# A change to a kernel

A Trainium2 kernel in raw Bass. Each change is traced through the code before it is run; then its result is given, and at the end why.

## The inputs

The reference program's inputs, by name, type and shape:

~~~text
x: float32 [4, 512, 512]
ctx_2048: float32 [4, 512, 512]
L0_attn_W_qkv: float32 [512, 1536]
L0_attn_W_out: float32 [512, 512]
L0_attn_b_out: float32 [512]
L0_xattn_Wq: float32 [512, 512]
L0_xattn_Wk: float32 [512, 512]
L0_xattn_Wv: float32 [512, 512]
L0_ffn_router_weight: float32 [512, 64]
L0_ffn_gate_proj: float32 [64, 512, 192]
L0_ffn_up_proj: float32 [64, 512, 192]
L0_ffn_down_proj: float32 [64, 192, 512]
~~~

## The kernel

This version passes the check below. Parts that the changes do not touch are left out, as marked.

~~~python
from contextlib import ExitStack
import concourse.bass as bass
from concourse import mybir
F32 = mybir.dt.float32
F32R = mybir.dt.float32r
BF16 = mybir.dt.bfloat16
I32 = mybir.dt.int32
U32 = mybir.dt.uint32
ALU = mybir.AluOpType
ACT = mybir.ActivationFunctionType
AX = mybir.AxisListType
P = 128
B, S, D = 4, 512, 512
T = S // P
NT = B * T
C = D // P
H1, D1 = 16, 32
H2, D2 = 32, 16
E, I, TOPK = 64, 192, 8
CAP = 256
CT = CAP // P
LN_EPS, RMS_EPS = 1e-5, 1e-6
MASKED = -1e30
START = 1
K_IDENT, K_TRI, K_MASK, K_ROPE = 0, 128, 256, 256 + 3 * 256
K_IOTA = K_ROPE + 4 * T * D1
K_TOK = K_IOTA + E
K_COLS = K_TOK + NT
class Phase:
    def __init__(self, nc, ctx, tag):
        self.nc, self.ctx, self.tag, self.sems = nc, ctx, tag, []
    def sb(self, name, shape, dt=F32):
        return self.ctx.enter_context(self.nc.sbuf_tensor(f"{self.tag}_{name}", shape, dt))
    def ps(self, name, shape, dt=F32):
        return self.ctx.enter_context(self.nc.psum_tensor(f"{self.tag}_{name}", shape, dt))
    def sem(self, name):
        self.sems.append(self.ctx.enter_context(self.nc.semaphore(f"{self.tag}_{name}")))
        return self.sems[-1]
    def main_block(self):
        self.ctx.callback(self.clear)
        return self.ctx.enter_context(self.nc.Block())
    def clear(self):
        with self.nc.Block() as block:
            @block.sync
# ... lines 45 to 55 stand in the diff
        m = Phase(nc, ctx, "sa")
        ident = m.sb("ident", [P, P])
        identb = m.sb("identb", [P, P], BF16)
        maskf = m.sb("maskf", [P, 3, 2 * P])
        mask = m.sb("mask", [P, 3, 2 * P], BF16)
        rope = m.sb("rope", [P, 4, T, D1])
        bias = m.sb("bias", [P, D])
        wh = m.sb("wh", [P, C, 3, D], F32R)
        wl = m.sb("wl", [P, C, 3, D], F32R)
        oh = m.sb("oh", [P, C, D], F32R)
        ol = m.sb("ol", [P, C, D], F32R)
        raw = m.sb("raw", [P, 2, 3 * D])
        ld_x = [m.sem(f"ld_x{t}") for t in range(T)]
        st_x = [m.sem(f"st_x{t}") for t in range(T)]
        (init, s_gate, s_bst, s_mv, s_ve, s_rs, s_xn, s_xT, s_xh, s_xl, s_q, s_k, s_v, s_t, s_r, s_hi, s_lo, s_vv, s_trA, s_trD,
         s_evA, s_evD, s_mx, s_ri, s_pn, s_oh, s_ol, s_op, s_x1, s_x1b) = [m.sem(n) for n in (
             "init gate bst mv ve rs xn xT xh xl q k v t r hi lo vv trA trD "
             "evA evD mx ri pn oh ol op x1 x1b").split()]
        s_sc = [m.sem(f"sc{i}") for i in range(2)]
        s_ex = [m.sem(f"ex{i}") for i in range(2)]
        s_pv = [m.sem(f"pv{i}") for i in range(2)]
        counters = [s_gate, s_bst, s_mv, s_ve, s_rs, s_xn, s_xT, s_xh, s_xl, s_q, s_k, s_v, s_t, s_r, s_hi, s_lo,
                    s_vv, s_trA, s_trD, s_evA, s_evD, s_mx, s_ri, s_pn, s_oh, s_ol, s_op, s_x1, s_x1b]
        counters += st_x + s_sc + s_ex + s_pv
        with ExitStack() as c2, nc.Block() as block:
            s = Phase(nc, c2, "sw")
            s_c, s_cb = s.sem("const"), s.sem("cast")
            s_w = [s.sem(f"raw{i}") for i in range(2)]
            w_hi, w_lo = s.sem("hi"), s.sem("lo")
            c2.callback(s.clear)
            @block.sync
            def _(sp):
                for counter in counters:
                    sp.sem_inc(counter, START)
                sp.dma_start(ident[:], consts[:, K_IDENT:K_IDENT + P]).then_inc(s_c, 16)
                sp.dma_start(maskf[:].rearrange("p a b -> p (a b)"), consts[:, K_MASK:K_MASK + 768]).then_inc(s_c, 16)
                sp.dma_start(rope[:].rearrange("p a b c -> p (a b c)"),
                             consts[:, K_ROPE:K_ROPE + 4 * T * D1]).then_inc(s_c, 16)
                sp.dma_start(bias[:], b_out.rearrange("(a n) -> a n", a=1).to_broadcast([P, D])).then_inc(s_c, 16)
                for c in range(2 * C):
                    if c >= 2:
                        sp.wait_ge(w_lo, c - 1)
                    if c < C:
                        sp.dma_start(raw[:, c % 2, :], w_qkv[c * P:(c + 1) * P, :]).then_inc(s_w[c % 2], 16)
                    else:
                        sp.dma_start(raw[:, c % 2, 0:D], w_out[(c - C) * P:(c - C + 1) * P, :]).then_inc(s_w[c % 2], 16)
                sp.wait_ge(s_c, 64)
            def parts(c):
                if c < C:
                    return raw[:, c % 2, :].rearrange("p (f t) -> p t f", t=3), wh[:, c], wl[:, c]
                return raw[:, c % 2, 0:D], oh[:, c - C], ol[:, c - C]
            @block.scalar
            def _(act):
                for c in range(2 * C):
                    src, hi, lo = parts(c)
                    act.wait_ge(s_w[c % 2], 16 * (c // 2 + 1))
                    act.activation(hi, src, ACT.Copy).then_inc(w_hi, 1)
            @block.vector
            def _(dve):
                dve.wait_ge(s_c, 64)
                dve.tensor_copy(identb[:], ident[:]).then_inc(s_cb, 1)
                dve.tensor_copy(mask[:], maskf[:]).then_inc(s_cb, 1)
                for c in range(2 * C):
                    src, hi, lo = parts(c)
                    dve.wait_ge(w_hi, c + 1)
                    dve.tensor_tensor(lo, src, hi.bitcast(F32), ALU.subtract).then_inc(w_lo, 1)
        xs = m.sb("x", [P, T, D])
        st6 = m.sb("st6", [P, T, 6])
        mv = m.sb("mv", [P, T, 2])
        ve = m.sb("ve", [P, T])
        half = m.sb("half", [P, 1])
        eps = m.sb("eps", [P, 1])
        gate = m.sb("gate", [P, 1])
        rstd = m.sb("rstd", [P, T])
        xn = m.sb("xn", [P, D])
        xh = m.sb("xh", [P, C, P], F32R)
        xl = m.sb("xl", [P, C, P], F32R)
        t1 = m.sb("t1", [P, 2, D])
        t2 = m.sb("t2", [P, 2, D])
        rot = m.sb("rot", [P, 2, D])
# ... lines 136 to 150 left out
        class Steps:
            def body(self, b):
                for step in (self.norm, self.q, self.k, self.v):
                    step(b, 0)
                for t in range(T):
                    ahead = t + 1 < T
                    if ahead:
# ... lines 158 to 160 left out
                    if ahead:
                        self.q(b, t + 1)
                    self.group(b, t, 1)
                    if ahead:
                        self.k(b, t + 1)
                    self.group(b, t, 2)
                    if ahead:
# ... lines 168 to 228 left out
        def _(act):
            class Work(Steps):
                def norm(self, b, t):
# ... lines 232 to 234 left out
                    act.activation(xh[:], b0[:], ACT.Copy).then_inc(s_xh, 1)
                def q(self, b, t):
# ... lines 237 to 239 left out
                    act.activation(stack[:, 0, :, 0:2 * D1].rearrange("p h (r d) -> p h r d", r=2),
                                   rot[:, 0].rearrange("p (h d) -> p h d", h=H1).unsqueeze(2).to_broadcast([P, H1, 2, D1]),
                                   ACT.Copy).then_inc(s_hi, 1)
                def k(self, b, t):
# ... lines 244 to 246 left out
                    act.activation(pair, rot[:, 1].rearrange("p (h d) -> p h d", h=H1).unsqueeze(2).to_broadcast([P, H1, 2, D1]),
                                   ACT.Copy).then_inc(s_hi, 1)
                def v(self, b, t):
                    n = b * T + t
                    act.wait_ge(s_v, START + n + 1)
                    act.activation(v[:, t].rearrange("p h d -> p (h d)"), bq[2][:], ACT.Copy).then_inc(s_vv, 1)
                def turn(self, b, t):
                    n = b * T + t
                    for i in range(4):
                        act.wait_ge(s_trA, START + 8 * n + i + 1)
                        act.activation(turned(2 * i, t), bt[0][0:3 * D1], ACT.Copy).then_inc(s_evA, 1)
                def evac(self, b, t, g):
# ... lines 259 to 261 left out
                    act.activation(pT[:, g % 2, 0], bt[0][:], ACT.Copy).then_inc(s_evA, 1)
# ... lines 263 to 272 left out
                def end(self, b, t):
# ... lines 274 to 277 left out
                    act.activation(oTh[:], b0[:], ACT.Copy).then_inc(s_oh, 1)
# ... lines 279 to 281 left out
        def _(dve):
            def swapped(ps):
                return ps[:].rearrange("p (h i c) -> p h i c", h=H1, c=2)[:, :, :, ::-1]
            class Work(Steps):
                def norm(self, b, t):
# ... lines 287 to 294 left out
                    dve.tensor_scalar(xn[:], xs[:, t], mv[:, t, 0:1], rstd[:, t:t + 1], ALU.subtract,
                                      ALU.mult).then_inc(s_xn, 1)
                    dve.wait_ge(s_xh, START + n + 1)
                    dve.tensor_tensor(xl[:], b0[:], xh[:].bitcast(F32), ALU.subtract).then_inc(s_xl, 1)
                def rotate(self, b, t, i, arrived):
# ... lines 300 to 311 left out
                    dve.tensor_tensor(dst, rot[:, i].rearrange("p (h d) -> p h d", h=H1),
                                      stack[:, i, :, 0:D1].bitcast(F32), ALU.subtract).then_inc(s_lo, 1)
# ... lines 314 to 338 left out
                def end(self, b, t):
# ... lines 340 to 342 left out
                    dve.tensor_tensor(oTl[:], b0[:], oTh[:].bitcast(F32), ALU.subtract).then_inc(s_ol, 1)
# ... lines 344 to 348 left out
        def _(pe):
            pe.wait_ge(init, 4)
            class Work(Steps):
# ... lines 352 to 358 left out
                def project(self, i, done):
                    product(pe, bq[i][:], lambda c: xh[:, c], lambda c: xl[:, c], lambda c: wh[:, c, i],
                            lambda c: wl[:, c, i], C).then_inc(done, 1)
                def q(self, b, t):
                    n = b * T + t
                    pe.wait_ge(s_xh, START + n + 1)
# ... lines 365 to 420 left out
                def end(self, b, t):
# ... lines 422 to 426 left out
                    product(pe, bq[0][:], lambda c: oTh[:, c], lambda c: oTl[:, c], lambda c: oh[:, c],
# ... lines 428 to 430 left out
def cross_attention(nc, consts, context, wq, wk, wv, w_router, x1, x2, xn3, logits):
# ... lines 432 to 434 left out
    with ExitStack() as ctx:
        m = Phase(nc, ctx, "xa")
        ident = m.sb("ident", [P, P])
        wh = m.sb("wh", [P, 3, C, D], F32R)
        wl = m.sb("wl", [P, 3, C, D], F32R)
        rh = m.sb("rh", [P, C, E], F32R)
        rl = m.sb("rl", [P, C, E], F32R)
# ... lines 442 to 455 left out
        s_xT, s_xh, s_xl, s_pr, s_sq, s_ss, s_ms, s_rr = [counter(n) for n in "xT xh xl pr sq ss ms rr".split()]
# ... lines 457 to 461 left out
        with ExitStack() as c2, nc.Block() as block:
            s = Phase(nc, c2, "xw")
            raw = s.sb("raw", [P, 3, C, D])
            rr = s.sb("router", [P, C, E])
            w_c, w_r = s.sem("const"), s.sem("router")
            w_w = [s.sem(f"raw{i}") for i in range(3)]
# ... lines 468 to 470 left out
            def _(sp):
# ... lines 472 to 474 left out
                for i, w in enumerate((wq, wk, wv)):
                    sp.dma_start(raw[:, i], w.rearrange("(c p) d -> p c d", p=P)).then_inc(w_w[i], 16)
# ... lines 477 to 483 left out
            def _(pe):
                pe.wait_ge(w_c, 16)
                for n in range(3 * C):
# ... lines 487 to 491 left out
                    for f in range(C):
                        last = pe.transpose(ring[n % 2][:, 0, f * P:(f + 1) * P], raw[:, i, f, c * P:(c + 1) * P], ident[:])
                    last.then_inc(w_t, 1)
            @block.scalar
            def _(act):
                for n in range(3 * C):
                    act.wait_ge(w_t, n + 1)
                    act.activation(wh[:, n // C, n % C], ring[n % 2][:, 0], ACT.Copy).then_inc(w_hi, 1)
                act.wait_ge(w_r, 16)
                act.activation(rh[:], rr[:], ACT.Copy).then_inc(w_hi, 1)
            @block.vector
            def _(dve):
                dve.memset(out_ps[:], 0.0).then_inc(w_zo, 1)
                for n in range(3 * C):
                    dve.wait_ge(w_hi, n + 1)
                    dve.tensor_tensor(wl[:, n // C, n % C], ring[n % 2][:, 0], wh[:, n // C, n % C].bitcast(F32),
                                      ALU.subtract).then_inc(w_lo, 1)
                dve.wait_ge(w_hi, 3 * C + 1)
                dve.tensor_tensor(rl[:], rr[:], rh[:].bitcast(F32), ALU.subtract).then_inc(w_lo, 1)
# ... lines 511 to 586 left out
        def _(act):
            act.wait_ge(init, 3)
            def high_x(b, j):
# ... lines 590 to 592 left out
                act.activation(xh[:, j % 2], xT_banks[j % 2][:, :, :] if j % 2 == 0 else xT_banks[1], ACT.Copy)\
                   .then_inc(s_xh, 1)
            def heads(b, j):
# ... lines 596 to 599 left out
                if j < T:
                    for i, bank in enumerate(banks):
                        kv = bank.rearrange("p (h d c) -> p h d c", d=D2, c=2)
                        last = act.activation(sq[:, 16 * i:16 * i + 16], kv[:, :, :, 0], ACT.Square)
                        act.activation(v[:, j, 16 * i:16 * i + 16, 0:D2], kv[:, :, :, 1], ACT.Copy).then_inc(s_vv, 1)
# ... lines 605 to 611 left out
                act.activation(places, kn[:].unsqueeze(2).to_broadcast([P, H2, 2, D2]), ACT.Copy).then_inc(s_hi, 1)
            def turned(b, j):
                n = b * KQ + j
                for q in range(4):
                    if j < T:
                        act.wait_ge(s_tr, START + 4 * n + q + 1)
                        act.activation(kT[0:64, 4 * q:4 * q + 4, 0, j * P:(j + 1) * P], turn_banks[q % 2][0:64],
                                       ACT.Copy).then_inc(s_eA, 1)
                    elif q % 2 == 0:
                        act.wait_ge(s_tr, START + 4 * n + q + 1)
                        act.activation(qT[:, 4 * q:4 * q + 4, (j - T) * P:(j - T + 1) * P], turn_banks[0],
                                       ACT.Copy).then_inc(s_eA, 1)
# ... lines 624 to 639 left out
        def _(dve):
            dve.wait_ge(init, 3)
            def low_x(b, j):
                dve.wait_ge(s_xh, START + b * ITEMS + j + 1)
                dve.tensor_tensor(xl[:, j % 2], xT_banks[j % 2][:, :, :] if j % 2 == 0 else xT_banks[1],
                                  xh[:, j % 2].bitcast(F32), ALU.subtract).then_inc(s_xl, 1)
# ... lines 646 to 656 left out
            def normalise(b, j):
# ... lines 658 to 662 left out
                dve.tensor_scalar(xn[:, t % 2], xs[:, t], mv[:, t, 0:1], rstd[:, t:t + 1], ALU.subtract,
                                  ALU.mult).then_inc(s_xn, 1)
            def heads(b, j):
# ... lines 666 to 673 left out
                for i, bank in enumerate(product_bank(j)):
                    if j < T:
                        src, hs = bank.rearrange("p (h d c) -> p h d c", d=D2, c=2)[:, :, :, 0], slice(16 * i, 16 * i + 16)
                    else:
                        src, hs = bank.rearrange("p (h d) -> p h d", d=D2), slice(0, H2)
                    nh = src.shape[1]
                    last = dve.tensor_tensor(kn[:, hs], src, rr[:, hs].unsqueeze(2).to_broadcast([P, nh, D2]), ALU.mult)
                last.then_inc(s_kn, 1)
                dve.wait_ge(s_hi, START + n + 1)
                at = 1 if j < T else 2
                dve.tensor_tensor(stack[:, :, at * D2:(at + 1) * D2], kn[:], stack[:, :, 0:D2].bitcast(F32),
                                  ALU.subtract).then_inc(s_lo, 1)
# ... lines 686 to 695 left out
            with dve.Fori(0, B) as b:
# ... lines 697 to 721 left out
                for j in range(KQ, ITEMS):
# ... lines 723 to 725 left out
                    dve.tensor_copy(logits[:, bass.ds(b * T + (j - KQ), 1), :].rearrange("p a e -> p (a e)"),
                                    product_bank(j)[0][:, 0:E]).then_inc(s_lg, 1)
        @block.tensor
        def _(pe):
            def turn_x(b, j):
# ... lines 731 to 738 left out
                src = cx[:, j] if j < T else xn[:, j % 2]
                for c in range(C):
                    last = pe.transpose(xT_banks[j % 2][:, c, :], src[:, c * P:(c + 1) * P], ident[:])
                last.then_inc(s_xT, 1)
            def project(b, j):
                n = b * ITEMS + j
                pe.wait_ge(s_xh, START + n + 1)
# ... lines 746 to 756 left out
                for w, bank in zip((1, 2) if j < T else (0,), product_bank(j)):
                    if j < KQ:
                        last = product(pe, bank, lambda c: xh[:, i, c], lambda c: xl[:, i, c], lambda c: wh[:, w, c],
                                       lambda c: wl[:, w, c], C)
                    else:
                        last = product(pe, bank[:, 0:E], lambda c: xh[:, i, c], lambda c: xl[:, i, c], lambda c: rh[:, c],
# ... lines 763 to 824 left out
def route(nc, consts, logits, slot, weight, token, slots_dram, ybuf):
    NONE = E * CAP
    with ExitStack() as ctx:
# ... lines 828 to 840 left out
        onehot = m.sb("onehot", [P, NT, TOPK, E], BF16)
        picked = m.sb("picked", [P, NT, TOPK, E])
        mask = m.sb("mask", [P, NT, E], BF16)
        before = m.sb("before", [P, NT, E], BF16)
        base = m.sb("base", [P, E])
        over = m.sb("over", [P, NT, E])
        place = m.sb("place", [P, NT, E])
# ... lines 848 to 852 left out
        pos = m.ps("pos", [P, 2, NT // 2, E])
# ... lines 854 to 858 left out
        iota = k_sb[:, K_IOTA:K_IOTA + E]
# ... lines 860 to 891 left out
        def _(act):
            act.wait_ge(s_top, 1)
            act.activation(diff[:], diff[:], ACT.Exp).then_inc(s_exp, 1)
        @block.tensor
        def _(pe):
            pe.wait_ge(s_before, 1)
            for i in range(2):
                half = slice(i * NT // 2, (i + 1) * NT // 2)
                pe.matmul(pos[:, i], tri[:], mask[:, half], start=True, stop=False)
                last = pe.matmul(pos[:, i], ones[:], before[:, half], start=False, stop=True)
            last.then_inc(s_pos, 1)
            pe.wait_ge(s_slot, 3)
            pe.transpose(turned[:], filledf[:], k_sb[:, K_IDENT:K_IDENT + P]).then_inc(s_tt, 1)
        @block.vector
        def _(dve):
            count = [0]
            def then(ins):
                count[0] += 1
                ins.then_inc(s_d, 1)
                dve.wait_ge(s_d, count[0])
            dve.wait_ge(ld, 16)
            dve.tensor_copy(tri[:], k_sb[:, K_TRI:K_TRI + P])
            dve.memset(ones[:], 1.0)
            dve.memset(before[:, 0], 0.0)
            dve.tensor_copy(ids[:], k_sb[:, K_TOK:K_TOK + NT])
            dve.tensor_scalar(base[:], iota, float(CAP), None, ALU.mult)
            for n in range(NT):
                last = dve.max(top[:, n], logits[:, n])
            then(last)
            for n in range(NT):
                last = dve.max_index(index[:, n], top[:, n], logits[:, n])
            then(last)
            dve.tensor_tensor(diff[:], top[:], top[:, :, 0:1].to_broadcast([P, NT, TOPK]), ALU.subtract).then_inc(s_top, 1)
            then(dve.tensor_copy(indexf[:], index[:]))
            then(dve.tensor_tensor(onehot[:].rearrange("p n k e -> p (n k) e"),
                                   indexf[:].rearrange("p n k -> p (n k)").unsqueeze(2).to_broadcast([P, NT * TOPK, E]),
                                   iota.unsqueeze(1).to_broadcast([P, NT * TOPK, E]), ALU.is_equal))
            with nc.allow_low_precision(reason="sums of at most 16 ones"):
                then(dve.tensor_reduce(mask[:], onehot[:].rearrange("p n k e -> p n e k"), AX.X, ALU.add))
            for n in range(1, NT):
                ins = dve.tensor_tensor(before[:, n], before[:, n - 1], mask[:, n - 1], ALU.add)
                then(ins) if n < NT - 1 else ins.then_inc(s_before, 1)
            dve.wait_ge(s_pos, 1)
            places = pos[:].rearrange("p a n e -> p (a n) e")
            dve.tensor_scalar(over[:], places, float(CAP), float(2 * NONE), ALU.is_ge, ALU.mult)
            then(dve.tensor_tensor(place[:], places, base[:].unsqueeze(1).to_broadcast([P, NT, E]), ALU.add))
            then(dve.tensor_tensor(place[:], place[:], over[:], ALU.add))
            for i in range(2):
                h = slice(i * NT // 2, (i + 1) * NT // 2)
                last = dve.tensor_tensor(picked[:, h], onehot[:, h],
                                         place[:, h].unsqueeze(2).to_broadcast([P, NT // 2, TOPK, E]), ALU.mult)
            then(last)
            then(dve.tensor_reduce(slotf[:], picked[:], AX.X, ALU.add))
            then(dve.tensor_scalar(slotf[:], slotf[:], float(NONE), None, ALU.min))
            dve.tensor_copy(slot[:], slotf[:].rearrange("p n k -> p (n k)")).then_inc(s_slot, 1)
            dve.wait_ge(s_exp, 1)
            then(dve.tensor_reduce(total[:], diff[:], AX.X, ALU.add))
            then(dve.reciprocal(total[:], total[:]))
            dve.tensor_tensor(weight[:].rearrange("p (n k) -> p n k", k=TOPK), diff[:],
                              total[:].unsqueeze(2).to_broadcast([P, NT, TOPK]), ALU.mult).then_inc(s_slot, 1)
            dve.wait_ge(ld_f, 16)
            dve.tensor_copy(filledf[:], filled[:]).then_inc(s_slot, 1)
            dve.wait_ge(s_tt, 1)
            dve.tensor_copy(token[:], turned[:]).then_inc(s_slot, 1)
def experts(nc, consts, token, xn3, w_gate, w_up, w_down, ybuf):
    R = I - P
    with ExitStack() as ctx:
        m = Phase(nc, ctx, "ex")
        ident = m.sb("ident", [P, P])
        raw = m.sb("raw", [P, 2, C, 2, I])
        rawd = m.sb("rawd", [P, 2, 2, D])
        wh = m.sb("wh", [P, 2, C, 3, P], F32R)
        wl = m.sb("wl", [P, 2, C, 3, P], F32R)
        dh = m.sb("dh", [P, 2, 2, D], F32R)
        dl = m.sb("dl", [P, 2, 2, D], F32R)
        gate = m.sb("gate", [P, 5])
        now = m.sb("now", [P, 2, CT], I32)
        xg = m.sb("xg", [P, 2, CT, D])
        xh = m.sb("xh", [P, 2, C, CAP], F32R)
        xl = m.sb("xl", [P, 2, C, CAP], F32R)
# ... lines 972 to 978 stand in the diff
        bb = [m.ps(f"bb{i}", [P, CAP]) for i in range(2)]
        by = [m.ps(f"by{i}", [P, D]) for i in range(2)]
        ld_w = [m.sem(f"ld_w{i}") for i in range(2)]
        ld_d = [m.sem(f"ld_d{i}") for i in range(2)]
        ld_g = [m.sem(f"ld_g{i}") for i in range(2)]
        st_y = [[m.sem(f"st_y{i}{j}") for j in range(2)] for i in range(2)]
        w_c, w_g, s_now = m.sem("const"), m.sem("gate"), m.sem("now")
        counters = st_y[0] + st_y[1]
        def counter(name):
            counters.append(m.sem(name))
            return counters[-1]
        s_wh, s_wl, s_dh, s_dl, s_xT, s_xh, s_xl, s_gu = [counter(n) for n in "wh wl dh dl xT xh xl gu".split()]
        s_sg, s_h, s_hh, s_hl, s_dn, s_yA, s_yD = [counter(n) for n in "sg h hh hl dn yA yD".split()]
        with nc.Block() as block:
            @block.sync
            def _(sp):
                for c in counters:
                    sp.sem_inc(c, START)
                sp.dma_start(ident[:], consts[:, K_IDENT:K_IDENT + P]).then_inc(w_c, 16)
                sp.wait_ge(w_c, 16)
            @block.gpsimd
            def _(pool):
                pool.memset(gate[:], 0.0).then_inc(w_g, 1)
                pool.wait_ge(w_g, 1)
        def wait(eng, sem, count):
            if not isinstance(count, int) or count > 0:
                eng.wait_ge(sem, START + count)
        def loop(eng, first, step, last):
            first()
            step(0, 0, 0)
            with eng.Fori(0, E // 2 - 1) as r:
                step(2 * r + 1, 1, r)
                step(2 * r + 2, 0, r + 1)
            step(E - 1, 1, E // 2 - 1)
            last()
        def nothing():
            pass
        def expert(a, e):
            return a[e:e + 1] if isinstance(e, int) else a[bass.ds(e, 1)]
        block = m.main_block()
        @block.sync
        def _(sp):
            def load(e, i, r):
# ... lines 1022 to 1031 stand in the diff
                    at = CT * e + j
# ... lines 1033 to 1039 stand in the diff
                store(E - 1, 1)
# ... lines 1041 to 1050 stand in the diff
                pool.tensor_copy(now[:, i], at).then_inc(s_now, 1)
                pool.wait_ge(s_now, e + 1)
                pool.tensor_tensor(gate[:, 3 + i:4 + i], gate[:, 0:1], gate[:, 0:1], ALU.add)
# ... lines 1054 to 1077 stand in the diff
            def inner(e, i):
# ... lines 1079 to 1106 stand in the diff
                    dve.tensor_tensor(xl[:, i, :, at], bx[j][:], xh[:, i, :, at].bitcast(F32), ALU.subtract).then_inc(s_xl, 1)
            def inner(e, i):
# ... lines 1109 to 1127 stand in the diff
                pe.wait_ge(ld_g[i], 16 * CT * (r + 1))
                for j in range(CT):
                    wait(pe, s_xl, CT * e + j - 1)
                    for c in range(C):
                        last = pe.transpose(bx[j][:, c, :], xg[:, i, j, c * P:(c + 1) * P], ident[:])
# ... lines 1133 to 1140 stand in the diff
                    last = product(pe, out, lambda c: wh[:, i, c, n], lambda c: wl[:, i, c, n], lambda c: xh[:, i, c],
# ... lines 1142 to 1165 stand in the diff
        xs = m.sb("x", [P, 2, D])
        yg = m.sb("y", [P, 2, TOPK, D])
        gate = m.sb("gate", [P, 5])
        now = m.sb("now", [P, 2, TOPK], I32)
        s_g, s_now = m.sem("gate"), m.sem("now")
        ld_x = [m.sem(f"ld_x{i}") for i in range(2)]
        ld_y = [m.sem(f"ld_y{i}") for i in range(2)]
        st = [m.sem(f"st{i}") for i in range(2)]
        s_acc = [m.sem(f"acc{i}") for i in range(2)]
        counters = st + s_acc
        with nc.Block() as block:
            @block.sync
            def _(sp):
                for c in counters:
                    sp.sem_inc(c, START)
            @block.gpsimd
            def _(pool):
                pool.memset(gate[:], 0.0).then_inc(s_g, 1)
                pool.wait_ge(s_g, 1)
        block = m.main_block()
        @block.sync
        def _(sp):
            with sp.Fori(0, NT // 2) as r:
                for i in range(2):
                    sp.wait_ge(st[i], START + 16 * r)
                    sp.dma_start(xs[:, i], x2[bass.ds(2 * r + i, 1)].rearrange("a p d -> (a p) d")).then_inc(ld_x[i], 16)
                for i in range(2):
                    sp.wait_ge(s_acc[i], START + TOPK * (r + 1))
                    sp.dma_start(out[bass.ds(2 * r + i, 1)].rearrange("a p d -> (a p) d"), xs[:, i]).then_inc(st[i], 16)
            for i in range(2):
                sp.wait_ge(st[i], START + 16 * NT // 2)
        @block.gpsimd
        def _(pool):
            with pool.Fori(0, NT // 2) as r:
                for i in range(2):
                    pool.wait_ge(s_acc[i], START + TOPK * r)
                    pool.tensor_tensor(gate[:, 1 + i:2 + i], gate[:, 0:1], gate[:, 0:1], ALU.add)
                    pool.tensor_copy(now[:, i], slot[:, bass.ds((2 * r + i) * TOPK, TOPK)]).then_inc(s_now, 1)
                    pool.wait_ge(s_now, 2 * r + i + 1)
                    pool.tensor_tensor(gate[:, 3 + i:4 + i], gate[:, 0:1], gate[:, 0:1], ALU.add)
                    for k in range(TOPK):
                        pool.indirect_dma_start(
                            out=yg[:, i, k, :], out_offset=None, in_=ybuf,
                            in_offset=bass.IndirectOffsetOnAxis(now[:, i, k:k + 1], 0)).then_inc(ld_y[i], 16)
        @block.vector
        def _(dve):
            with dve.Fori(0, NT // 2) as r:
                for i in range(2):
                    dve.wait_ge(ld_x[i], 16 * (r + 1))
                    dve.wait_ge(ld_y[i], 16 * TOPK * (r + 1))
                    for k in range(TOPK):
                        if k:
                            dve.wait_ge(s_acc[i], START + TOPK * r + k)
                        dve.scalar_tensor_tensor(xs[:, i], yg[:, i, k], weight[:, bass.ds((2 * r + i) * TOPK + k, 1)],
                                                 xs[:, i], ALU.mult, ALU.add).then_inc(s_acc[i], 1)
def decoder_layer(nc, consts, x, context, w_qkv, w_out, b_out, wq, wk, wv, w_router, w_gate, w_up, w_down, out):
    def tiles(a):
        return a.rearrange("b (t p) d -> (b t) p d", p=P)
    x1 = nc.dram_tensor("x1", (NT, P, D), F32).ap()
    x2 = nc.dram_tensor("x2", (NT, P, D), F32).ap()
    xn3 = nc.dram_tensor("xn3", (NT, P, D), F32).ap()
    slots = nc.dram_tensor("slots", (E * CAP, 1), I32).ap()
    ybuf = nc.dram_tensor("ybuf", (E * CAP + 1, D), F32).ap()
    self_attention(nc, consts, tiles(x), w_qkv, w_out, b_out, x1)
    with nc.sbuf_tensor("logits", [P, NT, E], F32) as logits:
        cross_attention(nc, consts, tiles(context), wq, wk, wv, w_router, x1, x2, xn3, logits)
        with nc.sbuf_tensor("slot", [P, NT * TOPK], I32) as slot, nc.sbuf_tensor("weight", [P, NT * TOPK], F32) as weight, \
                nc.sbuf_tensor("token", [P, E * CT], I32) as token:
            route(nc, consts, logits, slot, weight, token, slots, ybuf)
            experts(nc, consts, token, xn3.rearrange("n p d -> (n p) d"), w_gate, w_up, w_down, ybuf)
            combine(nc, slot, weight, x2, ybuf, tiles(out))
def constants():
    import numpy as np
    i = np.arange(P)
    k = np.zeros((P, K_COLS), np.float32)
    k[:, K_IDENT:K_IDENT + P] = np.eye(P)
    k[:, K_TRI:K_TRI + P] = i[:, None] < i[None, :]
    own = np.where(i[None, :] <= i[:, None], 0.0, MASKED)
    past = np.where(i[None, :] >= i[:, None], 0.0, MASKED)
    none = np.full((P, P), MASKED)
# ... lines 1246 to 1252 left out
    for n, table in enumerate((cos * scale, sin * scale, cos, sin)):
        at = K_ROPE + n * T * D1
        k[:, at:at + T * D1] = table.reshape(T, P, D1).transpose(1, 0, 2).reshape(P, T * D1)
    k[:, K_IOTA:K_IOTA + E] = np.arange(E)
# ... lines 1257 to 1274 left out
~~~

## The check

Each version is built for the chip and then run in the instruction-level simulator with its race detector on. The run must end, and the outputs must be finite and agree with the reference within bounds. A version can fail by a data race, a semaphore race, a deadlock, NaN or inf, wrong values, a read of memory that it has not written, or a refusal by the build. The simulator fills memory that was never written with NaN and refuses most reads of bytes that still belong to an earlier tile.

## Change 1, to the kernel above

~~~diff
--- before.py
+++ after.py
@@ -45,11 +45,11 @@
             def _(sp):
                 for s in self.sems:
                     sp.sem_clear(s)
-def product(pe, out, hi_l, lo_l, hi_r, lo_r, chunks):
+def product(pe, out, hi_l, lo_l, hi_r, lo_r, chunks, stop=True):
     for c in range(chunks):
         pe.matmul(out, hi_l(c), hi_r(c), start=(c == 0), stop=False)
         pe.matmul(out, hi_l(c), lo_r(c), start=False, stop=False)
-        last = pe.matmul(out, lo_l(c), hi_r(c), start=False, stop=(c == chunks - 1))
+        last = pe.matmul(out, lo_l(c), hi_r(c), start=False, stop=(stop and c == chunks - 1))
     return last
 def self_attention(nc, consts, x, w_qkv, w_out, b_out, x1):
     with ExitStack() as ctx:
@@ -972,7 +972,7 @@
         sg = m.sb("sg", [P, 2, 2, CAP])
         h = m.sb("h", [P, 2, 2, CAP])
         hh = m.sb("hh", [P, 2, 2, CAP], F32R)
-        hl = m.sb("hl", [P, 2, 2, CAP], F32R)
+        hl = m.sb("hl", [P, 2, CAP], F32R)
         y = m.sb("y", [P, 2, CT, D])
         bx = [m.ps(f"bx{i}", [P, C, P]) for i in range(2)]
         ba = [m.ps(f"ba{i}", [P, 2, CAP]) for i in range(2)]
@@ -1022,10 +1022,11 @@
                 wait(sp, s_wl, 2 * e - 2)
                 for n, w in enumerate((w_gate, w_up)):
                     sp.dma_start(raw[:, i, :, n, :], expert(w, e).rearrange("a (c p) f -> p (a c) f", p=P)).then_inc(ld_w[i], 16)
-                wait(sp, s_dl, 2 * e - 2)
+                wait(sp, s_dl, e - 1)
                 w = expert(w_down, e)
                 sp.dma_start(rawd[:, i, 0, :], w[:, 0:P, :].rearrange("a p d -> (a p) d")).then_inc(ld_d[i], 16)
-                sp.dma_start(rawd[0:R, i, 1, :], w[:, P:I, :].rearrange("a p d -> (a p) d")).then_inc(ld_d[i], 16)
+                for rows in (slice(0, R), slice(R, P)):
+                    sp.dma_start(rawd[rows, i, 1, :], w[:, P:I, :].rearrange("a p d -> (a p) d")).then_inc(ld_d[i], 16)
             def store(e, i):
                 for j in range(CT):
                     sp.wait_ge((s_yA, s_yD)[j], START + e + 1)
@@ -1033,7 +1034,8 @@
                     rows = ybuf[at * P:(at + 1) * P, :] if isinstance(e, int) else ybuf[bass.ds(at * P, P), :]
                     sp.dma_start(rows, y[:, i, j]).then_inc(st_y[i][j], 16)
             def step(e, i, r):
-                load(e, i, r)
+                if not isinstance(e, int) or e < E - 1:
+                    load(e + 1, 1 - i, r + i)
                 if not isinstance(e, int) or e > 0:
                     store(e - 1, 1 - i)
             def last():
@@ -1041,10 +1043,10 @@
                 for i in range(2):
                     for j in range(CT):
                         sp.wait_ge(st_y[i][j], START + 16 * E // 2)
-            loop(sp, nothing, step, last)
+            loop(sp, lambda: load(0, 0, 0), step, last)
         @block.gpsimd
         def _(pool):
-            def step(e, i, r):
+            def gather(e, i, r):
                 wait(pool, s_xT, 2 * e - 2)
                 pool.tensor_tensor(gate[:, 1 + i:2 + i], gate[:, 0:1], gate[:, 0:1], ALU.add)
                 at = token[:, CT * e:CT * e + CT] if isinstance(e, int) else token[:, bass.ds(CT * e, CT)]
@@ -1054,24 +1056,28 @@
                 for j in range(CT):
                     pool.indirect_dma_start(out=xg[:, i, j, :], out_offset=None, in_=xn3,
                                             in_offset=bass.IndirectOffsetOnAxis(now[:, i, j:j + 1], 0)).then_inc(ld_g[i], 16)
-            loop(pool, nothing, step, nothing)
+            def low(e, i):
+                pool.wait_ge(s_dh, START + e + 1)
+                pool.tensor_tensor(dl[:, i], rawd[:, i], dh[:, i].bitcast(F32), ALU.subtract).then_inc(s_dl, 1)
+            def step(e, i, r):
+                if not isinstance(e, int) or e < E - 1:
+                    gather(e + 1, 1 - i, r + i)
+                low(e, i)
+            loop(pool, lambda: gather(0, 0, 0), step, nothing)
         def weight_parts(i):
-            for src, at in ((raw[:, i, :, :, 0:P], slice(0, 2)), (raw[:, i, :, :, P:I], None)):
-                if at:
-                    yield src, wh[:, i, :, at, :], wl[:, i, :, at, :]
-                else:
-                    yield src, *(w[:, i, :, 2, :].rearrange("p c (n f) -> p c n f", n=2) for w in (wh, wl))
+            yield raw[:, i, :, :, 0:P], wh[:, i, :, 0:2, :], wl[:, i, :, 0:2, :]
+            yield raw[:, i, :, :, P:I], *(w[:, i, :, 2, :].rearrange("p c (n f) -> p c n f", n=2) for w in (wh, wl))
         @block.scalar
         def _(act):
-            def cut(e, i, r):
+            def weights(e, i, r):
                 act.wait_ge(ld_w[i], 32 * (r + 1))
                 wait(act, s_gu, e - 1)
                 for src, hi, _ in weight_parts(i):
                     act.activation(hi, src, ACT.Copy).then_inc(s_wh, 1)
-                act.wait_ge(ld_d[i], 32 * (r + 1))
+                act.wait_ge(ld_d[i], 48 * (r + 1))
                 wait(act, s_dn, 2 * e - 2)
-                act.activation(dh[:, i, 0], rawd[:, i, 0], ACT.Copy).then_inc(s_dh, 1)
-                act.activation(dh[0:R, i, 1], rawd[0:R, i, 1], ACT.Copy).then_inc(s_dh, 1)
+                act.activation(dh[:, i], rawd[:, i], ACT.Copy).then_inc(s_dh, 1)
+            def tokens(e, i):
                 for j in range(CT):
                     act.wait_ge(s_xT, START + CT * e + j + 1)
                     act.activation(xh[:, i, :, j * P:(j + 1) * P], bx[j][:], ACT.Copy).then_inc(s_xh, 1)
@@ -1079,28 +1085,35 @@
                 act.wait_ge(s_gu, START + e + 1)
                 act.activation(sg[:, i, 0], ba[i][:, 0], ACT.Silu).then_inc(s_sg, 1)
                 act.activation(sg[0:R, i, 1], bb[i][0:R], ACT.Silu).then_inc(s_sg, 1)
+            def inner_high(e, i):
                 act.wait_ge(s_h, START + 2 * e + 2)
                 act.activation(hh[:, i, 0], h[:, i, 0], ACT.Copy).then_inc(s_hh, 1)
                 act.activation(hh[0:R, i, 1], h[0:R, i, 1], ACT.Copy).then_inc(s_hh, 1)
             def store(e, i, r):
                 act.wait_ge(s_dn, START + 2 * e + 1)
-                act.wait_ge(st_y[i][0], START + 16 * r) if not isinstance(r, int) or r > 0 else None
+                wait(act, st_y[i][0], 16 * r)
                 act.activation(y[:, i, 0], by[0][:], ACT.Copy).then_inc(s_yA, 1)
+            def first():
+                weights(0, 0, 0)
+                tokens(0, 0)
             def step(e, i, r):
+                ahead = not isinstance(e, int) or e < E - 1
+                if ahead:
+                    weights(e + 1, 1 - i, r + i)
                 inner(e, i)
-                if not isinstance(e, int) or e < E - 1:
-                    cut(e + 1, 1 - i, r + i)
-                store(e, i, r)
-            loop(act, lambda: cut(0, 0, 0), step, nothing)
+                if ahead:
+                    tokens(e + 1, 1 - i)
+                inner_high(e, i)
+                if not isinstance(e, int) or e > 0:
+                    store(e - 1, 1 - i, r - 1 + i)
+            loop(act, first, step, lambda: store(E - 1, 1, E // 2 - 1))
         @block.vector
         def _(dve):
-            def cut(e, i, r):
+            def weights(e, i):
                 dve.wait_ge(s_wh, START + 2 * e + 2)
                 for src, hi, lo in weight_parts(i):
                     dve.tensor_tensor(lo, src, hi.bitcast(F32), ALU.subtract).then_inc(s_wl, 1)
-                dve.wait_ge(s_dh, START + 2 * e + 2)
-                dve.tensor_tensor(dl[:, i, 0], rawd[:, i, 0], dh[:, i, 0].bitcast(F32), ALU.subtract).then_inc(s_dl, 1)
-                dve.tensor_tensor(dl[0:R, i, 1], rawd[0:R, i, 1], dh[0:R, i, 1].bitcast(F32), ALU.subtract).then_inc(s_dl, 1)
+            def tokens(e, i):
                 for j in range(CT):
                     dve.wait_ge(s_xh, START + CT * e + j + 1)
                     at = slice(j * P, (j + 1) * P)
@@ -1109,19 +1122,28 @@
                 dve.wait_ge(s_sg, START + 2 * e + 2)
                 dve.tensor_tensor(h[:, i, 0], ba[i][:, 1], sg[:, i, 0], ALU.mult).then_inc(s_h, 1)
                 dve.tensor_tensor(h[0:R, i, 1], bb[i][R:2 * R], sg[0:R, i, 1], ALU.mult).then_inc(s_h, 1)
+            def inner_low(e, i):
                 dve.wait_ge(s_hh, START + 2 * e + 2)
-                dve.tensor_tensor(hl[:, i, 0], h[:, i, 0], hh[:, i, 0].bitcast(F32), ALU.subtract).then_inc(s_hl, 1)
-                dve.tensor_tensor(hl[0:R, i, 1], h[0:R, i, 1], hh[0:R, i, 1].bitcast(F32), ALU.subtract).then_inc(s_hl, 1)
+                dve.tensor_tensor(hl[:, i], h[:, i, 0], hh[:, i, 0].bitcast(F32), ALU.subtract).then_inc(s_hl, 1)
+                dve.tensor_tensor(hh[R:2 * R, i, 1], h[0:R, i, 1], hh[0:R, i, 1].bitcast(F32), ALU.subtract).then_inc(s_hl, 1)
             def store(e, i, r):
                 dve.wait_ge(s_dn, START + 2 * e + 2)
-                dve.wait_ge(st_y[i][1], START + 16 * r) if not isinstance(r, int) or r > 0 else None
+                wait(dve, st_y[i][1], 16 * r)
                 dve.tensor_copy(y[:, i, 1], by[1][:]).then_inc(s_yD, 1)
+            def first():
+                weights(0, 0)
+                tokens(0, 0)
             def step(e, i, r):
+                ahead = not isinstance(e, int) or e < E - 1
+                if ahead:
+                    weights(e + 1, 1 - i)
                 inner(e, i)
-                if not isinstance(e, int) or e < E - 1:
-                    cut(e + 1, 1 - i, r + i)
-                store(e, i, r)
-            loop(dve, lambda: cut(0, 0, 0), step, nothing)
+                if ahead:
+                    tokens(e + 1, 1 - i)
+                inner_low(e, i)
+                if not isinstance(e, int) or e > 0:
+                    store(e - 1, 1 - i, r - 1 + i)
+            loop(dve, first, step, lambda: store(E - 1, 1, E // 2 - 1))
         @block.tensor
         def _(pe):
             def turn(e, i, r):
@@ -1133,8 +1155,6 @@
                     last.then_inc(s_xT, 1)
             def up(e, i):
                 pe.wait_ge(s_wl, START + 2 * e + 2)
-                pe.wait_ge(s_wh, START + 2 * e + 2)
-                pe.wait_ge(s_xh, START + CT * e + CT)
                 pe.wait_ge(s_xl, START + CT * e + CT)
                 wait(pe, s_h, 2 * e - 2)
                 for n, out in enumerate((ba[i][:, 0], ba[i][:, 1], bb[i][:])):
@@ -1142,24 +1162,24 @@
                                    lambda c: xl[:, i, c], C)
                 last.then_inc(s_gu, 1)
             def down(e, i):
-                pe.wait_ge(s_dl, START + 2 * e + 2)
+                pe.wait_ge(s_dl, START + e + 1)
                 pe.wait_ge(s_hl, START + 2 * e + 2)
                 for j in range(CT):
                     wait(pe, (s_yA, s_yD)[j], e)
                     at = slice(j * P, (j + 1) * P)
-                    rows = (P, R)
-                    last = product(pe, by[j][:], lambda c: hh[0:rows[c], i, c, at], lambda c: hl[0:rows[c], i, c, at],
-                                   lambda c: dh[0:rows[c], i, c], lambda c: dl[0:rows[c], i, c], 2)
-                    last.then_inc(s_dn, 1)
+                    product(pe, by[j][:], lambda c: hh[:, i, 0, at], lambda c: hl[:, i, at], lambda c: dh[:, i, 0],
+                            lambda c: dl[:, i, 0], 1, stop=False)
+                    pe.matmul(by[j][:], hh[:, i, 1, at], dh[:, i, 1], start=False, stop=False)
+                    pe.matmul(by[j][:], hh[:, i, 1, at], dl[:, i, 1], start=False, stop=True).then_inc(s_dn, 1)
             def first():
                 turn(0, 0, 0)
-                up(0, 0)
             def step(e, i, r):
+                up(e, i)
                 if not isinstance(e, int) or e < E - 1:
                     turn(e + 1, 1 - i, r + i)
-                    up(e + 1, 1 - i)
-                down(e, i)
-            loop(pe, first, step, nothing)
+                if not isinstance(e, int) or e > 0:
+                    down(e - 1, 1 - i)
+            loop(pe, first, step, lambda: down(E - 1, 1))
 def combine(nc, slot, weight, x2, ybuf, out):
     with ExitStack() as ctx:
         m = Phase(nc, ctx, "co")
~~~

### Trace

1. Hunks, in order.
- `product` gains `stop=True`; only the last matmul's stop flag depends on it.
- `hl` goes from [P,2,2,CAP] to [P,2,CAP].
- SP `load`: the `s_dl` wait becomes `e - 1`; `rawd` chunk 1 is loaded twice, into rows 0:64 and 64:128, so `ld_d` rises by 48 per expert.
- SP `step` loads `e + 1`; `load(0, 0, 0)` moves to the start.
- Pool: `gather` runs one expert ahead; new `low` writes `dl`, one `s_dl` per expert.
- `weight_parts` is rewritten.
- ACT: `cut` splits into `weights` and `tokens`; `dh` is one instruction, one `s_dh`; `inner_high` is split off; `store` lags by one.
- DVE: the same split; the `dl` work leaves; the chunk 1 low part goes to `hh[R:2R, i, 1]`.
- PE: two waits are dropped from `up`; `down` has five matmuls and lags by one.

2. Arithmetic of `down`. With R = 64, chunk 0 contributes hh0·dh0 + hh0·dl0 + hl0·dh0 through `product(..., 1, stop=False)`, with start set at c = 0. Chunk 1 as stationary operand holds high in rows 0:64 and low in rows 64:128; `dh[:, i, 1]` and `dl[:, i, 1]` hold the same 64 weight rows twice. The two added matmuls give hi·dh + lo·dh and hi·dl + lo·dl. That is the old sum plus a tiny lo·lo term. One start and one stop fall on `by[j]`, one 2 KiB bank. Values agree.

3. Are all 128 rows written before PE reads them? `rawd` rows 64:128 come from the second `rows` pass, source `w[:, P:I, :]`, 64 by 512. ACT writes all of `dh[:, i]`, Pool all of `dl[:, i]`. `hh[0:R, i, 1]` is ACT's, `hh[R:2*R, i, 1]` is DVE's second `s_hl` instruction. `down(e)` waits `s_hl` at START+2e+2, covering both DVE instructions, and these followed `s_hh` at START+2e+2. Closed.

4. Operand legality. `dve.tensor_tensor(hh[R:2 * R, i, 1], h[0:R, i, 1], hh[0:R, i, 1].bitcast(F32), ...)`: both SBUF inputs start at partition 0, so the Trainium skill's vector-engine warning about two SBUF inputs in different quadrants does not apply; the output starts at 64 with 64 partitions. Input and output are disjoint rows. Pool's `low` touches only SBUF (`rawd`, `dh`, `dl`), all [P,2,D], so the GPSIMD ban on PSUM is respected. It is elementwise, each core on its own partitions. An F32R output from Pool is new; the Trainium skill does not say that it is refused. This remains a small open risk.

5. Index arithmetic of the loop. `step(0,0,0)` loads (1, 1, 0). `step(2r+1,1,r)` loads (2r+2, 0, r+1); `step(2r+2,0,r+1)` loads (2r+3, 1, r+1). Every expert gets r = e//2. `step(63,1,31)` loads nothing. For `store(e - 1, 1 - i, r - 1 + i)`: e=1 gives (0,0,0); e=2r+2 gives (2r+1,1,r); e=63 gives (62,0,31); the closing call is (63,1,31). SP's final `START + 16 * E // 2` is START+512, 32 stores of 16. Correct.

6. Can a DMA count be met by other increments? `ld_d[i]` is waited at 48(r+1). The load of e+2 into the same slot waits `s_dl` ≥ START+e+1, after `low(e)`, which followed ACT's wait on `ld_d`. So two generations never overlap. `ld_w` is guarded likewise by `s_wl` at 2e-2 for expert e. `ld_g` for e is reissued only after `s_xT` 2e-2. No shared count.

7. Reuse of `rawd`, `dh`, `dl`. `load(e)` waits START+e-1 on `s_dl`: `low(e-2)` is the (e-1)th. Its `s_dh` wait also covers ACT's read. `dh[:, i]` for e waits `s_dn` START+2e-2, both halves of `down(e-2)`. Pool has no direct wait on PE for `dl[:, i]`; does it race? `low(e)` waits `s_dh` START+e+1, and that ACT instruction already waited for `down(e-2)`. Ordered transitively.

8. Reuse of `wh`, `wl`, `xh`, `xl`. ACT `weights(e+1)` waits `s_gu` START+e, so `up(e-1)` is finished; DVE follows through `s_wh`. `tokens(e+1)` comes later on ACT, after that same wait, so `xh[:, 1-i]` is free; `xl` follows `s_xh`. The removed `up` waits are implied: `s_wl` START+2e+2 follows DVE's `s_wh` START+2e+2, and `s_xl` START+2e+2 follows `s_xh` up to 2e+2.

9. Reuse of `hh`, `hl`, `h`, `sg`. ACT reaches `inner_high(e)` after `weights(e+1)`, whose `s_dn` wait is START+2e, beyond `down(e-2)`. At e=63 no `weights(64)` exists; `weights(63)` waited 2·63-2 = 124, exactly through `down(61)`. DVE writes `hl` and the upper `hh` rows after `s_hh`, so they inherit this. `sg[:, i]` follows `s_gu(e)`, and `up(e)` waited `s_h` 2e-2. `h[:, i]` at e follows `s_sg(e)`, then `up(e)`, which PE issues after `down(e-2)`'s `s_hl` wait; DVE's `inner_low(e-2)` had waited for ACT's `s_hh`. Closed.

10. PSUM. `ba[i]` and `bb[i]` are rewritten by `up(e)` after `s_h` 2e-2, which also follows `s_sg`. If `bb0` and `bb1` shared a bank, `up(e)` still waits `s_xl` for e, and DVE `tokens(e)` is issued after `inner(e-1)` while ACT's Silu reads precede via `s_sg`. For the DVE read, the vector queue is strict FIFO and `s_xl` comes from a later instruction. `bx[j]` waits `s_xl` at 2e+j-1, the previous expert's tile j. `by[j]` waits for `store(e-1)` through `s_yA`/`s_yD` START+e.

11. Deadlock, first trips. PE: turn(0), up(0), turn(1); then up(1), turn(2), down(0). ACT: weights(0), tokens(0), weights(1), inner(0), tokens(1), inner_high(0); then weights(2), which needs `s_gu` START+1 and `s_dn` START+2. `down(0)` stands behind up(1) and turn(2) on PE: up(1) needs `weights(1)` and `tokens(1)`, both in step 0; turn(2) needs `s_xl` 3 and 4, expert 1's tiles, and gather(2), which needs `s_xT` START+2 from turn(0). `low(0)` needs only `weights(0)`. `s_hl` for expert 0 is in DVE step 0. No cycle.

12. Deadlock, middle and last trips. At step e, ACT waits for `down(e-1)`; it needs `s_hl` 2e from step e-1, `low(e-1)`, and `store(e-2)` from step e-1. `load(e+1)` needs `s_wl` 2e and `s_dl` e, from steps e-2 and e-1. SP's preceding `store(e-2)` is fed in step e-1. All point backward. At the end: up(63), down(62), then down(63); `inner_low(63)` and `low(63)` do not wait on later work. `y[:, i]` waits 16r prior bytes-landed counts per slot, matching r stores.

13. Space: `hl` shrinks, no buffer grows. `yield src, *(...)` produces three values for `for src, hi, lo`, and the views match the old ones.

14. Forecast. No fault emerged. The riskiest new access is Pool's write of `dl[:, i]` against PE's read two experts earlier; `wait(act, s_dn, 2*e - 2)` ahead of the `dh` instruction, then Pool's `s_dh` wait, closes it. The residual doubt is a build rule on Pool's F32R output or the shifted-partition write. A pass is expected.

Verdict before the run: it passes the check (chance of passing: 88 in 100).

### Result

The version passed the check.

## Why change 1 passed

A near version deadlocked:

~~~text
DeadlockException: Deadlock detected!
simulate(): machine quiescent with 8 timeline(s) still parked — deadlock:
  Core 0: ACT waits for SP, SP waits for ACT.
  The program has branches, so an instruction said to be still to come may never run.
  Core 0: ACT is stuck at I-6717 (FusedRegOps, just before kernel.py:1075): ex_ld_w0 (Sem224) is 32 and must be >= 64. SP I-5501 (DMACopy, kernel.py:1024) would add 16, but comes 6 instructions after I-6705, where SP is stuck; 1 more instruction would add to it.
[cut]
~~~

From that version to this one:

~~~diff
--- before.py
+++ after.py
@@ -1035,5 +1035,6 @@
                     sp.dma_start(rows, y[:, i, j]).then_inc(st_y[i][j], 16)
             def step(e, i, r):
-                load(e, i, r)
+                if not isinstance(e, int) or e < E - 1:
+                    load(e + 1, 1 - i, r + i)
                 if not isinstance(e, int) or e > 0:
                     store(e - 1, 1 - i)
@@ -1043,5 +1044,5 @@
                     for j in range(CT):
                         sp.wait_ge(st_y[i][j], START + 16 * E // 2)
-            loop(sp, nothing, step, last)
+            loop(sp, lambda: load(0, 0, 0), step, last)
         @block.gpsimd
         def _(pool):
~~~

The change could most easily have broken in the order of SP's queue against ACT's. In step e, ACT now runs `weights(e + 1, 1 - i, r + i)` before `store(e - 1, 1 - i, r - 1 + i)`. `weights` opens with `act.wait_ge(ld_w[i], 32 * (r + 1))`. SP's `store(e-1)` waits for the `s_yA` count that ACT's `store(e-1)` adds. So SP must issue the load of e+1 before its own `store(e-1)`; `load(e + 1, 1 - i, r + i)` at the head of SP's `step` does that, with `load(0, 0, 0)` moved in front of the loop.

The near version kept `load(e, i, r)` there. In step 1 SP issued `load(1)` and then stood at `store(0)`, needing `s_yA` at START+1; likely this is the SP instruction I-6705. ACT in its step 1 stood at `weights(2)`, where r = 1 requires 64 on `ld_w0`. Only expert 0's two DMAs had landed, 32, exactly as the message prints. The missing load lay behind SP's wait, and ACT's `store(0)` behind ACT's wait.

In the passing version, `load(e+1)` follows only `store(e-2)`, which ACT feeds in step e-1. The rule comes from the code and the message: a queue's later instruction cannot satisfy a wait that blocks that queue.

The trace in hindsight. The forecast was right. Step 12 decided it: "SP's preceding `store(e-2)` is fed in step e-1" is the order that the near version lacked. Step 11's first trips list neither SP's queue nor the `ld_w` wait of `weights(2)`, which is where the near version stopped. Step 14 ranked Pool's write of `dl` above this placement, although the near version's run shows that the SP order was the place one edit away from a deadlock. The pass settles for the build and simulator the doubts left in steps 4 and 14: Pool's F32R output and the vector write from partitions 0 to 63 into 64 to 127 were accepted. Neither is thereby shown on a chip (not run).

To carry over. When a consumer's next-item preparation moves ahead of its current store, check that the loading queue issues that next load before any wait which the same store must satisfy, tracing the first trips with real counts.
